# A change to a kernel

A Trainium2 kernel in raw Bass. Each change is traced through the code before it is run; then its result is given, and at the end why.

## The inputs

From the reference program:

~~~python
kernel_name = 'mk_perceiver_d1_seqx_r4_843d24'
~~~

The reference program's inputs, by name, type and shape:

~~~text
x: float32 [32, 64, 256]
ctx_768: float32 [32, 1601, 192]
L0_xattn_Wq: float32 [256, 1024]
L0_xattn_Wkv: float32 [192, 2048]
L0_xattn_Wproj: float32 [1024, 256]
L0_xattn_bproj: float32 [256]
L0_attn_W_in: float32 [1024, 256]
L0_attn_conv_w: float32 [512, 4]
L0_attn_conv_b: float32 [512]
L0_attn_W_xproj: float32 [33, 512]
L0_attn_A_log: float32 [16]
L0_attn_D_param: float32 [512]
L0_attn_W_out: float32 [256, 512]
L0_ffn_gW1: float32 [256, 256]
L0_ffn_gb1: float32 [256]
L0_ffn_gW2: float32 [8, 256]
L0_ffn_gb2: float32 [8]
L0_ffn_eW1: float32 [8, 1024, 256]
L0_ffn_eb1: float32 [8, 1024]
L0_ffn_eW2: float32 [8, 256, 1024]
L0_ffn_eb2: float32 [8, 256]
~~~

## The kernel

This version passes the check below. Parts that the changes do not touch are left out, as marked.

~~~python
from contextlib import ExitStack
import numpy as np
import concourse.bass as bass
from concourse import mybir
F32 = mybir.dt.float32
F16 = mybir.dt.float16
ALU = mybir.AluOpType
ACT = mybir.ActivationFunctionType
AX_X = mybir.AxisListType.X
P = 128
B, T, C = 32, 64, 256
J, CTX = 1601, 192
H, DK = 16, 64
HP = H // 2
PAIR_TOK = 2 * T
NPAIR = B // 2
# ... lines 17 to 21 left out
EPS = 1e-5
DI, DS, DC = 512, 16, 4
# ... lines 24 to 30 left out
class LayerNorm:
    def __init__(self, nc, ctx, tag, X, ident, psum, xT, nhalf, xn=None):
        def sb(name, shape):
            return ctx.enter_context(nc.sbuf_tensor(f"{tag}_{name}", shape, F32))
        def sem(name):
            return ctx.enter_context(nc.semaphore(f"{tag}_{name}"))
        self.X, self.ident, self.psum, self.xT, self.nhalf = X, ident, psum, xT, nhalf
        self.stats = sb("stats", [P, NPAIR, 6])
        self.diff = sb("diff", [P, NPAIR])
        self.var = sb("var", [P, NPAIR])
        self.mean = sb("mean", [P, NPAIR])
        self.rstd = sb("rstd", [P, NPAIR])
        self.xn = xn if xn is not None else sb("xn", [P, NPAIR, C])
        self.stats_done = sem("stats_done")
        self.var_done = sem("var_done")
        self.rstd_done = sem("rstd_done")
# ... lines 47 to 49 left out
        self.kept = sem("kept")
    def statistics(self, dve):
        st = self.stats
        with dve.Fori(0, NPAIR // 8) as i:
            for u in range(8):
                n = i * 8 + u
                dve.bn_stats(st[:, bass.ds(n, 1), :].rearrange("p a s -> p (a s)"),
                             self.X[:, bass.ds(n, 1), :].rearrange("p a c -> p (a c)")).then_inc(self.stats_done, 1)
        dve.wait_ge(self.stats_done, NPAIR)
        dve.tensor_tensor(self.diff[:, :], st[:, :, 1], st[:, :, 4], ALU.subtract).then_inc(self.stats_done, 1)
        dve.tensor_tensor(self.mean[:, :], st[:, :, 1], st[:, :, 4], ALU.add).then_inc(self.stats_done, 1)
        dve.tensor_tensor(self.var[:, :], st[:, :, 2], st[:, :, 5], ALU.add).then_inc(self.stats_done, 1)
        dve.wait_ge(self.stats_done, NPAIR + 1)
        dve.scalar_tensor_tensor(self.rstd[:, :], self.diff[:, :], 0.25, self.diff[:, :], ALU.mult,
                                 ALU.mult).then_inc(self.stats_done, 1)
        dve.wait_ge(self.stats_done, NPAIR + 4)
        dve.tensor_scalar(self.mean[:, :], self.mean[:, :], 0.5, None, ALU.mult).then_inc(self.stats_done, 1)
        dve.scalar_tensor_tensor(self.diff[:, :], self.var[:, :], 1.0 / C, self.rstd[:, :], ALU.mult,
                                 ALU.add).then_inc(self.stats_done, 1)
        dve.wait_ge(self.stats_done, NPAIR + 6)
        dve.tensor_scalar(self.var[:, :], self.diff[:, :], EPS, None, ALU.add).then_inc(self.var_done, 1)
    def vector(self, dve):
        self.statistics(dve)
        dve.wait_ge(self.rstd_done, 1)
        for n in range(NPAIR):
            dve.tensor_scalar(self.xn[:, n, :], self.X[:, n, :], self.mean[:, n:n + 1], self.rstd[:, n:n + 1],
                              ALU.subtract, ALU.mult).then_inc(self.normed, 1)
    def gpsimd(self, pool):
        pool.wait_ge(self.var_done, 1)
        pool.tensor_tensor(self.rstd[:, :], self.var[:, :], self.nhalf[:, :], ALU.pow).then_inc(self.rstd_done, 1)
    def turn(self, pe, g):
        pe.wait_ge(self.normed, 2 * g + 2)
        if g >= 4:
            pe.wait_ge(self.kept, g - 3)
# ... lines 84 to 88 left out
    def keep(self, act, g):
        act.wait_ge(self.turned, g + 1)
        act.activation(self.xT[:, :, 2 * g * P:(2 * g + 2) * P].rearrange("p k (n t) -> p k n t", n=2),
                       bank(self.psum, 4 + g % 4).rearrange("p (n k t) -> p k n t", n=2, k=2),
                       ACT.Copy).then_inc(self.kept, 1)
    def tensor(self, pe):
        for g in range(NPAIR // 2):
            self.turn(pe, g)
    def scalar(self, act):
        for g in range(NPAIR // 2):
# ... lines 99 to 101 left out
        half = Q0[:, :, :, :].rearrange("p s b n -> p (s b n)")
# ... lines 103 to 127 left out
def build(nc, a, out):
    with ExitStack() as top:
        def sem(name):
            return top.enter_context(nc.semaphore(name))
        def tensor_in(ctx):
            def sb(name, shape, dt=F32):
                return ctx.enter_context(nc.sbuf_tensor(name, shape, dt))
            return sb
        sb = tensor_in(top)
        psum = top.enter_context(nc.psum_tensor("psum", [P, 8 * 512], F32))
        X = sb("X", [P, NPAIR, C])
        ident = sb("ident", [P, P])
        nhalf = sb("nhalf", [P, NPAIR])
        xT = sb("xT", [P, 2, B * T + 2 * PAIR_TOK])
        XS = nc.dram_tensor("x_rows", (B * T, C), F32, kind="Internal").ap()
        with ExitStack() as mid:
            Q0 = tensor_in(mid)("Q0", [P, 4, 2, H * T], F16)
            ss = StateSpaceWeights(Q0, sem)
            attention(nc, a, sem, tensor_in, psum, X, ident, nhalf, xT, Q0, ss)
            state_space(nc, a, sem, tensor_in, psum, X, ident, nhalf, xT, XS, ss)
        experts(nc, a, out, sem, tensor_in, psum, X, ident, nhalf, xT)
# ... lines 149 to 155 stand in the diff
        qT = sb("qT", [P, HP, 2, PAIR_TOK], F16)
        Q = [Q0, sb("Q1", [P, 4, 2, H * T], F16)]
        yN = [sb(f"yN{i}", [P, JN, 2 * CTX], F16) for i in range(2)]
        yT = [sb(f"yT{i}", [P, 3, J + 1], F16) for i in range(2)]
        JH = 801
        PIECES, RING = 8, 3
        stage = [sb(f"stage{i}", [P, JH]) for i in range(RING)]
        prob = sb("prob", [P, J])
        ph = sb("ph", [P, JN * P], F16)
        pl = sb("pl", [P, JN * P], F16)
        hT = [sb(f"hT{i}", [P, JN, P], F16) for i in range(2)]
        lT = [sb(f"lT{i}", [P, JN, P], F16) for i in range(2)]
        Olo = sb("Olo", [P, CTX])
        Oh = [sb(f"Oh{i}", [P, 3 * P], F16) for i in range(2)]
        OT = sb("OT", [P, HP, 2, 3, P], F16)
        R = [sb(f"R{i}", [P, 2, 4, PAIR_TOK], F16) for i in range(2)]
        mx = sb("mx", [P, 4])
        nb = sb("nb", [P, 2])
        den = sb("den", [P, 4])
        rden = sb("rden", [P, 4])
        bpr = sb("bpr", [P, C])
# ... lines 177 to 188 stand in the diff
        psS = psum[:, 0:2048]
        psP = bank(psum, 4, C)
        psT = bank(psum, 5)
        psO = bank(psum, 6)
        psM = bank(psum, 7)
        wk_flat = WkD[:, :, :, :, :].rearrange("p w g h n -> p w (g h n)")
        CUTS = HP // 2
        def fold_bank(n):
            return bank(psum, 4 + n % 3).rearrange("p (g c) -> p g c", c=C)
# ... lines 198 to 231 left out
        NT = 16 * NPAIR
        BEHIND = 2
        def place(G):
            p, t = divmod(G, 16)
            b, tt = divmod(t, HP)
# ... lines 237 to 241 left out
        def half_cols(part):
            return slice(0, JH) if part % 2 == 0 else slice(JH, J)
        block = ctx.enter_context(nc.Block())
        @block.sync
        def _(sp):
            def load(K):
                be, part = divmod(K, PIECES)
                s, done = stage[K % RING], loaded[K % RING]
# ... lines 250 to 252 left out
                if part < 2:
                    cols = half_cols(part)
                    sp.dma_start(s[:, 0:cols.stop - cols.start], yt[0:P, cols]).then_inc(done, 16)
                elif part < 4:
                    cols = half_cols(part)
                    sp.dma_start(s[0:C1, 0:cols.stop - cols.start], yt[P:CTX, cols]).then_inc(done, 16)
                    sp.dma_start(s[C1:P, 0:cols.stop - cols.start], yt[P:CTX, cols]).then_inc(done, 16)
                elif part < 7:
                    m = 4 * (part - 4)
# ... lines 262 to 274 stand in the diff
            sp.dma_start(Wpr, a["Wproj"].rearrange("(g p) n -> p g n", p=P)).then_inc(wpr_in, 16)
# ... lines 276 to 281 stand in the diff
            def turn_o(G):
                p, t, b, tt = place(G)
                sp.wait_ge(o_kept, G + 1)
                if p:
                    sp.wait_ge(valued, 2 * (p - 1) + tt // 4 + 1)
                sp.dma_start_transpose(OT[:, tt, b, :, :], Oh[G % 2][:, :]).then_inc(o_turned[G % 2], 16)
            for G in range(NT + BEHIND + 1):
# ... lines 289 to 300 left out
                elif G < NT - 4:
                    if G == B * PIECES - PIECES - 2:
                        sp.wait_ge(scored, 2 * 16 * (NPAIR - 1))
# ... lines 304 to 307 left out
        def _(pool):
            def cut(K):
# ... lines 310 to 313 left out
                if be >= 2 and part == 0:
                    pool.wait_ge(scored, 2 * HP * (be - 1))
                if be >= 2 and part == 4:
                    pool.wait_ge(summed, HP * (be - 1))
                pool.wait_ge(loaded[K % RING], loaded_by(K))
                if part < 4:
                    cols = half_cols(part)
                    v = s[:, 0:cols.stop - cols.start]
                    if part < 2:
                        pool.tensor_copy(T_[:, 0, cols], v).then_inc(hi_cut, 1)
                        pool.wait_ge(hi_cut, K + 1)
                        pool.tensor_tensor(T_[:, 2, cols], v, T_[:, 0, cols], ALU.subtract).then_inc(piece_cut, 1)
                    else:
                        pool.tensor_copy(T_[:, 1, cols], v).then_inc(hi_cut, 1)
                        pool.wait_ge(hi_cut, K + 1)
                        pool.tensor_tensor(T_[0:C1, 1, cols], v[0:C1, :], T_[0:C1, 1, cols], ALU.subtract).then_inc(piece_cut, 1)
                else:
                    m, w, r = 4 * (part - 4), (4, 4, 4, 1)[part - 4], JR if part == 7 else P
                    v = s[0:r, 0:w * CTX].rearrange("p (m c) -> p m c", c=CTX)
                    pool.tensor_copy(N_[0:r, m:m + w, 0:CTX], v).then_inc(hi_cut, 1)
# ... lines 334 to 341 stand in the diff
            for G in range(NT):
                p, t = divmod(G, 16)
                if t == 8:
                    if p == 0:
# ... lines 346 to 373 stand in the diff
                    for h2 in range(2):
                        for w in range(2):
                            ins = pe.matmul(ps[:, (2 * c + h2) * P:(2 * c + h2 + 1) * P],
                                            WkD[:, w, g, h2, c * P:(c + 1) * P], qT[:, g, h2, :],
                                            start=(w == 0), stop=(w == 1))
                ins.then_inc(qk_done, 1)
            def score(G):
                p, t, b, tt = place(G)
                if tt == 0:
                    pe.wait_ge(piece_cut, PIECES * (G // HP) + 4)
                if t == 0:
                    pe.wait_ge(qk_lo, HP * (p + 1))
                if G:
                    pe.wait_ge(expd, G)
                for c in range(4):
                    lo, hi = 512 * c, min(J, 512 * (c + 1))
                    for n, (q, y) in enumerate([(0, 0), (1, 1), (0, 2), (2, 0), (3, 1)]):
                        ins = pe.matmul(psS[:, lo:hi], Q[p % 2][:, q, b, tt * P:(tt + 1) * P],
                                        yT[b][:, y, lo:hi], start=(n == 0), stop=(n == 4))
                    if c in (1, 3):
                        ins.then_inc(scored, 1)
            def gather(G):
                b = G // HP % 2
                if G % HP == 0:
                    pe.wait_ge(piece_cut, PIECES * (G // HP + 1))
# ... lines 399 to 409 left out
            def values(n):
                p, half = divmod(n, 2)
                for i in range(2):
                    pe.wait_ge(o_turned[i], 8 * (16 * p + HP + 4 * half + 4))
                for j in range(4):
                    g = 4 * half + j
                    for i, (s, w, part) in enumerate([(0, 0, 0), (2, 0, 0), (0, 1, 0), (1, 0, 1), (1, 1, 1)]):
                        for h2 in range(2):
                            cols = slice(h2 * DK, h2 * DK + DK)
                            ins = pe.matmul(psM[cols, j * P:(j + 1) * P].rearrange("p (b t) -> p b t", b=2),
                                            Wv16[:, w, g, part, cols], OT[:, g, :, s, cols], start=(i == 0), stop=(i == 4))
                ins.then_inc(valued, 1)
            def project(n):
# ... lines 423 to 426 left out
                for j in range(4):
                    for m, (o, w) in enumerate([(0, 0), (0, 1), (1, 0)]):
# ... lines 429 to 431 left out
            def turn_rows(g):
                pe.wait_ge(ln.normed, 2 * g + 2)
                for n in range(2):
                    for k in range(2):
                        ins = pe.transpose(psM[:, (2 * n + k) * P:(2 * n + k + 1) * P], xn[:, n, k * P:(k + 1) * P], ident[:, :])
                ins.then_inc(ln.turned, 1)
            def turn_next(g):
                pe.wait_ge(ln2.normed, 2 * g + 2)
                if g == 0:
                    pe.wait_ge(expd, NT)
                if g >= 4:
                    pe.wait_ge(ln2.kept, g - 3)
# ... lines 444 to 448 left out
                ins.then_inc(ln2.turned, 1)
            def fold(n):
# ... lines 451 to 456 left out
                for j in range(2):
# ... lines 458 to 460 left out
                    else:
                        for s in range(2):
                            pe.matmul(ps[:, j, 0:P], WvS[:, g, s, :], ident[:, :], start=(s == 0), stop=(s == 1))
                        for h2 in range(2):
                            cols = slice(h2 * DK, h2 * DK + DK)
                            for rows in (slice(0, C1), slice(C1, P)):
                                ins = pe.matmul(ps[rows, j, P + h2 * DK:P + h2 * DK + DK], WvS[:, g, 2, cols], ident[:, cols],
                                                start=True, stop=True)
# ... lines 469 to 477 stand in the diff
                if g in (0, 3):
                    pe.wait_ge(q_kept, g // 3 + 1)
                if g >= 4:
                    pe.wait_ge(qk_lo, g - 3)
                qk_group(g, bank(psum, (2 + g) % 4))
            for G in range(NT + BEHIND + 5):
# ... lines 484 to 495 left out
                if t == 4 and p:
                    if p + 1 < NPAIR:
                        pe.wait_ge(qk_lo, HP * (p + 1) + 2)
# ... lines 499 to 501 left out
                if t == 5 and p:
                    project(2 * p - 1)
                if t == 12 and p % 2 == 0 and p + 2 < NPAIR:
                    pe.wait_ge(qk_lo, HP * (p + 2))
                    turn_rows(p // 2 + 1)
                if t == 15 and G < NT:
# ... lines 508 to 514 stand in the diff
                if t in STEPS and p + 1 < NPAIR:
# ... lines 516 to 522 stand in the diff
                        pe.wait_ge(q_kept, 2 * p + 2 + i)
                    else:
                        pe.wait_ge(qk_lo, HP * (p + 1) + i - 2)
                        if t == 5 and p:
                            pe.wait_ge(r_kept, 2 * p)
                    if i < 2:
                        q_half(p + 1, i)
# ... lines 530 to 532 left out
        def _(act):
            def q_copy(n, ps=psM):
                half = n % 2
                act.wait_ge(q_done, n + 1)
                for h2 in range(2):
                    rows = slice(DK * h2, DK * h2 + DK)
                    ins = act.activation(qT[rows, 4 * half:4 * half + 4, h2, :], ps[rows, :].rearrange("p (g t) -> p g t", g=4),
                                         ACT.Copy)
                ins.then_inc(q_hi, 1)
            def qk_high(n, ps=psM):
                p, g = divmod(n, HP)
                act.wait_ge(qk_done, n + 1)
                for c in range(2):
                    ins = act.activation(Q[p % 2][:, c, :, 2 * g * T:(2 * g + 2) * T].rearrange("p b (h t) -> p h b t", h=2),
                                         ps[:, 2 * c * P:(2 * c + 2) * P].rearrange("p (h b t) -> p h b t", h=2, b=2),
                                         ACT.Copy)
# ... lines 549 to 555 left out
            def sum_low(G):
                act.wait_ge(summed, G + 1)
                act.wait_ge(recip, G + 1)
                act.activation(Olo[:, :], psO[:, CTX:2 * CTX], ACT.Copy, scale=rden[:, G % 4:G % 4 + 1]).then_inc(olo_kept, 1)
            def o_high(G):
# ... lines 561 to 563 left out
                act.activation(Oh[G % 2][:, 0:CTX], psT[:, 0:CTX], ACT.Copy).then_inc(o_hi, 1)
            def r_high(n):
                act.wait_ge(valued, n + 1)
                if n >= 2:
                    act.wait_ge(projected, n - 1)
                act.activation(R[n % 2][:, 0, :, :], psM.rearrange("p (g t) -> p g t", g=4), ACT.Copy).then_inc(r_hi, 1)
            def keep_next(g):
                act.wait_ge(ln2.turned, g + 1)
                act.activation(xT[:, :, 2 * g * P:(2 * g + 2) * P].rearrange("p k (n t) -> p k n t", n=2),
# ... lines 573 to 586 stand in the diff
                q_copy(half, bank(psum, half))
            for g in range(HP):
                qk_high(g, bank(psum, (2 + g) % 4))
            for G in range(NT + BEHIND + 5):
                p, t = divmod(G, 16)
                if G < NT:
                    exponentials(G)
# ... lines 594 to 604 left out
                if t == 12 and p % 2 == 0 and p + 2 < NPAIR:
# ... lines 606 to 608 left out
                if t in STEPS and p + 1 < NPAIR:
# ... lines 610 to 612 left out
                    else:
                        qk_high(HP * (p + 1) + i - 2)
        @block.vector
        def _(dve):
            def q_low(n, ps=psM):
                half = n % 2
                dve.wait_ge(q_hi, n + 1)
                for h2 in range(2):
                    rows, other = slice(DK * h2, DK * h2 + DK), slice(DK - DK * h2, P - DK * h2)
                    ins = dve.tensor_tensor(qT[other, 4 * half:4 * half + 4, h2, :], ps[rows, :].rearrange("p (g t) -> p g t", g=4),
                                            qT[rows, 4 * half:4 * half + 4, h2, :], ALU.subtract)
                ins.then_inc(q_kept, 1)
            def qk_low(n, ps=psM):
                p, g = divmod(n, HP)
                dve.wait_ge(qk_hi, n + 1)
                for c in range(2):
                    hi, lo = (Q[p % 2][:, s, :, 2 * g * T:(2 * g + 2) * T].rearrange("p b (h t) -> p h b t", h=2)
                              for s in (c, 2 + c))
                    ins = dve.tensor_tensor(lo, ps[:, 2 * c * P:(2 * c + 2) * P].rearrange("p (h b t) -> p h b t", h=2, b=2),
                                            hi, ALU.subtract)
                ins.then_inc(qk_lo, 1)
            def maximum(G):
                m = 2 * (G % 2)
                for n, (lo, hi) in enumerate([(0, 1024), (1024, J)]):
                    dve.wait_ge(scored, 2 * G + n + 1)
                    dve.tensor_reduce(mx[:, m + n:m + n + 1], psS[:, lo:hi], AX_X, ALU.max).then_inc(maxed, 1)
                dve.wait_ge(maxed, 2 * G + 2)
                dve.tensor_scalar(nb[:, G % 2:G % 2 + 1], mx[:, m:m + 1], mx[:, m + 1:m + 2], -SCALE,
                                  ALU.max, ALU.mult).then_inc(biased, 1)
# ... lines 642 to 649 left out
            def normalise(G):
# ... lines 651 to 653 left out
                dve.scalar_tensor_tensor(psT[:, 0:CTX], psO[:, 0:CTX], rden[:, G % 4:G % 4 + 1], Olo[:, :], ALU.mult,
                                         ALU.add).then_inc(normed, 1)
            def o_low(G):
                o = Oh[G % 2]
                dve.wait_ge(o_hi, G + 1)
                dve.tensor_tensor(o[:, CTX:2 * P], psT[:, P:CTX], o[:, P:CTX], ALU.subtract)
                dve.tensor_tensor(o[:, 2 * P:], psT[:, 0:P], o[:, 0:P], ALU.subtract).then_inc(o_kept, 1)
            def r_low(n):
                dve.wait_ge(r_hi, n + 1)
                dve.tensor_tensor(R[n % 2][:, 1, :, :], psM.rearrange("p (g t) -> p g t", g=4), R[n % 2][:, 0, :, :],
                                  ALU.subtract).then_inc(r_kept, 1)
# ... lines 665 to 689 stand in the diff
                    pair = 2 * g + n
                    dve.tensor_scalar(xn[:, n, :], X[:, pair, :], ln.mean[:, pair:pair + 1], ln.rstd[:, pair:pair + 1],
                                      ALU.subtract, ALU.mult).then_inc(ln.normed, 1)
            def wk_low(g):
                w = slice(512 * g, 512 * g + 512)
                dve.wait_ge(wk_hi, g // 4 + 1)
                dve.tensor_tensor(wk_flat[:, 1, w], Wk32[:, w], wk_flat[:, 0, w], ALU.subtract).then_inc(wk_lo, 1)
            def fold_low(n):
                dve.wait_ge(wvp_hi, n + 1)
                dve.tensor_tensor(folded(1, n), fold_bank(n), folded(0, n), ALU.subtract).then_inc(wvp_kept, 1)
            dve.memset(nhalf[:, :], -0.5).then_inc(half_set, 1)
# ... lines 701 to 710 stand in the diff
            for g in range(HP):
                qk_low(g, bank(psum, (2 + g) % 4))
            for G in range(NT + BEHIND + 5):
                p, t = divmod(G, 16)
                if G < NT:
                    maximum(G)
# ... lines 717 to 720 left out
                if G == NT + 1:
                    dve.wait_ge(ln2.rstd_done, 1)
# ... lines 723 to 726 left out
                if G == NT + 3:
                    next_rows(range(8, NPAIR - 1))
                if BEHIND <= G < NT + BEHIND:
                    normalise(G - BEHIND)
                if G < 2:
                    for n in range(CUTS * G, CUTS * G + CUTS):
                        fold_low(n)
                if t == 4 and p:
# ... lines 735 to 742 stand in the diff
                        q_low(2 * p + 2 + i)
                    else:
                        qk_low(HP * (p + 1) + i - 2)
                if t == 6 and p:
                    dve.wait_ge(projected, 2 * p)
                    dve.wait_ge(x_biased, p)
                    dve.tensor_tensor(X[:, p - 1, :], psP, X[:, p - 1, :], ALU.add).then_inc(x_added, 1)
# ... lines 750 to 759 stand in the diff
    x_by_step = sem("x_by_step")
    x_stored = sem("x_stored")
    Dp, eA, ss_in = ss.Dp, ss.eA, ss.loaded
    GB = P // DS
    NG = B // GB
    GT = GB * T
# ... lines 766 to 768 left out
    with ExitStack() as ctx:
        sb = tensor_in(ctx)
        xD = sb("xD", [P, KD, B * T])
        zs = sb("zs", [P, KD, B * T])
        Xtm = sb("Xtm", [P, NG * TB, DI], F16)
        ABC = sb("ABC", [P, 3, NG, T])
        sel = sb("sel", [P, 8, P], F16)
        sel_in = sem("sel_in")
        ea_ready = sem("ea_ready")
        with ExitStack() as cs:
# ... lines 779 to 784 left out
            x16 = sbs("x16", [P, KD, TB, 2, 8 * GB], F16)
# ... lines 786 to 802 left out
            def _(sp):
                sp.dma_start(XS.rearrange("(n p) c -> p n c", p=P), X[:, :, :]).then_inc(x_stored, 16)
                by_batch = a["sel"].rearrange("(h t b) s m -> h b t s m", h=2, b=GB)
                for h in range(2):
                    for b in range(GB):
                        lo = 64 * h + 8 * b
                        sp.dma_start(sel[lo:lo + 8, :, :], by_batch[h, b]).then_inc(sel_in, 16)
                sp.wait_ge(x_stored, 16)
                rows = XS.rearrange("(b q j) c -> j b q c", q=T // 4, j=4)
                for j in range(4):
                    sp.dma_start(X[32 * j:32 * j + 32, :, :], rows[j]).then_inc(x_by_step, 16)
            def low(engine, g, tiles):
                engine.wait_ge(x_hi, g + 1)
                for k in tiles:
                    v = x16[:, k, :, :, :].rearrange("p c h (b t) -> p h b c t", b=GB)
                    ins = engine.tensor_tensor(v[:, 1], xs[g % 2][:, k, :].rearrange("p (b c t) -> p b c t", b=GB, c=TB),
                                               v[:, 0], ALU.subtract)
                ins.then_inc(x_lo, 1)
            @block.tensor
            def _(pe):
                def project(g, m):
# ... lines 824 to 829 left out
                    for k in (2, 3, 0, 1):
                        if m == 0 and g >= 2 and k == 0:
                            pe.wait_ge(xd_kept, g - 1)
                        for half in range(2):
                            ins = pe.matmul(bank(psum, 4 * m + k),
                                            Win[:, half, (4 * m + k) * P:(4 * m + k + 1) * P],
                                            xT[:, half, g * GT:(g + 1) * GT], start=(half == 0), stop=(half == 1))
                    ins.then_inc(in_done, 1)
                def turn(g, q):
                    half = bank(psum, 1 + q % 3).bitcast(F16)
# ... lines 840 to 855 left out
                def spread_dbl(first, last):
                    cols = slice(first * T, last * T)
                    for q in range(3):
                        for b in range(GB):
                            lo = (GB - 1 - b) * DS
                            ins = pe.matmul(psum[:, 2048 + q * NG * T + first * T:2048 + q * NG * T + last * T],
                                            spread[:, q, lo:lo + P], xd[:, first:last, b, :], start=(b == 0), stop=(b == GB - 1))
# ... lines 863 to 883 left out
            def _(act):
# ... lines 885 to 887 left out
                def copy_x(g):
# ... lines 889 to 891 left out
                    act.activation(xpad[:, :, :, DC - 1:],
                                   psum[:, 0:2048].rearrange("p (k b t) -> p k b t", k=KD, b=GB),
                                   ACT.Copy).then_inc(x_copied, 1)
                copy_x(0)
                for g in range(NG + 1):
# ... lines 897 to 900 left out
                    if g:
                        for q in range(4):
                            act.wait_ge(x_turned, 4 * (g - 1) + q + 1)
                            act.activation(Xtm[:, (g - 1) * TB + 2 * q:(g - 1) * TB + 2 * q + 2, :].rearrange("p a c -> p (a c)"),
                                           bank(psum, 1 + q % 3).bitcast(F16), ACT.Copy).then_inc(xtm_kept, 1)
                        act.wait_ge(xd_done, g)
                        act.activation(xd[:, g - 1, :, :].rearrange("p b t -> p (b t)"), psum[0:XR, 0:GT],
                                       ACT.Copy).then_inc(xd_kept, 1)
# ... lines 909 to 933 left out
            def _(dve):
                dve.wait_ge(ss_in, 128)
                for g in range(NG):
# ... lines 937 to 939 left out
                    for k in range(KD):
                        dve.tensor_scalar(xc[:, k, :].rearrange("p (b t) -> p b t", b=GB), xpad[:, k, :, DC - 1:],
                                          cw[:, k, DC - 1:DC], cb[:, k:k + 1], ALU.mult, ALU.add).then_inc(taps, 1)
                    for j in range(DC - 1):
                        if j == 1 and g:
                            low(dve, g - 1, (2, 3))
                        for k in range(KD):
                            dve.wait_ge(taps, 16 * g + 4 * j + k + 1)
                            v = xc[:, k, :].rearrange("p (b t) -> p b t", b=GB)
                            dve.scalar_tensor_tensor(v, xpad[:, k, :, j:j + T], cw[:, k, j:j + 1], v, ALU.mult,
                                                     ALU.add).then_inc(taps, 1)
# ... lines 951 to 955 left out
                    dve.tensor_tensor(xs[g % 2][:, :, :], xc[:, :, :], xs[g % 2][:, :, :], ALU.mult).then_inc(xs_done, 1)
# ... lines 957 to 965 left out
        h2 = [sb(f"h2_{g}", [P, DI]) for g in range(NG)]
# ... lines 967 to 998 left out
        def _(dve):
# ... lines 1000 to 1038 left out
            def own_c(f):
# ... lines 1040 to 1042 left out
                dve.tensor_tensor(lc, ABC[:, 1, :, 4 * f:4 * f + 4][:, :, :, None].to_broadcast([P, NG, 4, GB]),
                                  m8[:, :][:, None, None, :].to_broadcast([P, NG, 4, GB]), ALU.mult).then_inc(lc_done, 1)
            def gate(f):
                z = zs[:, :, :].rearrange("p k (g b t) -> p (k g) t b", g=NG, t=T)[:, :, 4 * f:4 * f + 4, :]
                dve.wait_ge(y_turned, f + 1)
                dve.tensor_tensor(z, psT.rearrange("p (k t b) -> p k t b", t=4, b=GB), z, ALU.mult).then_inc(gated, 1)
            def add(p):
# ... lines 1050 to 1052 left out
                dve.tensor_tensor(X[:, p, :], psW(p), X[:, p, :], ALU.add).then_inc(x2_added, 1)
            own_c(0)
            own_c(1)
            for t in range(T):
                f = t // 4
                for g in range(NG):
                    dve.wait_ge(u_done, NG * t + g + 1)
                    dve.wait_ge(h1_done, NG * t + g + 1)
                    dve.scalar_tensor_tensor(h2[g][:, :], psU[g], Bb[:, g, t:t + 1], h1[g][:, :], ALU.mult,
                                             ALU.add).then_inc(h2_done, 1)
# ... lines 1063 to 1072 left out
        def _(act):
# ... lines 1074 to 1079 left out
            def copy_sums(f):
# ... lines 1081 to 1083 left out
                act.activation(ysb[f % 2][:, :], psY[f % 2], ACT.Copy).then_inc(ysb_kept, 1)
# ... lines 1085 to 1093 left out
        def _(pool):
# ... lines 1095 to 1098 left out
            def through(i, g):
# ... lines 1100 to 1103 left out
                pool.tensor_tensor(o, z, x, ALU.add).then_inc(y_ready, 1)
# ... lines 1105 to 1166 left out
def experts(nc, a, out, sem, tensor_in, psum, X, ident, nhalf, xT):
    NQ = T // 4
    with ExitStack() as ctx:
        sb = tensor_in(ctx)
# ... lines 1171 to 1218 left out
        def cut(pool, st, j):
# ... lines 1220 to 1223 left out
            hi, lo = (v[st % 2][:, 4 * j:4 * j + 4, :].rearrange("p (k u) n -> p k (u n)", k=2) for v in (whi, wlo))
            pool.tensor_copy(hi, wrow).then_inc(hi_cut, 1)
            pool.wait_ge(hi_cut, n + 1)
            pool.tensor_tensor(lo, wrow, hi, ALU.subtract).then_inc(lo_cut, 1)
# ... lines 1228 to 1235 left out
        def keep_rows(act, st, j):
# ... lines 1237 to 1240 left out
            act.activation(wrow, psW.rearrange("p (k n) -> p k n", k=2), ACT.Copy).then_inc(row_kept, 1)
        with ExitStack() as cs:
# ... lines 1243 to 1255 left out
            ln = LayerNorm(nc, cs, "ln3", X, ident, psum, xT, nhalf, xn)
            block = cs.enter_context(nc.Block())
            @block.sync
            def _(sp):
# ... lines 1260 to 1262 left out
                with nc.allow_non_contiguous_dma(reason="small parameters"):
                    sp.dma_start(gb1[:, :], a["gb1"].rearrange("(k p) -> p k", p=P)).then_inc(w_small, 16)
                    for q in range(4):
                        sp.dma_start(gb2[32 * q:32 * q + 32, :],
                                     a["gb2"].rearrange("(e o) -> e o", o=1)[:, None, :].to_broadcast([E, 4, 1])).then_inc(w_small, 16)
                for q in range(3):
                    sp.dma_start(eb1r[32 * q:32 * q + 32, :], a["eb1"][:, None, :].to_broadcast([E, 4, DFF])).then_inc(w_small, 16)
                    sp.dma_start(eb2r[32 * q:32 * q + 32, :], a["eb2"][:, None, :].to_broadcast([E, 4, C])).then_inc(w_small, 16)
# ... lines 1271 to 1273 left out
            def _(pool):
                ln.gpsimd(pool)
                pool.wait_ge(w_small, 16 * 13)
                for m in range(2):
                    pool.tensor_copy(gW2w[:, m, :].rearrange("p (q e a) -> p q e a", q=4, e=E),
                                     gW2[:, m, :][:, None, :, None].to_broadcast([P, 4, E, 4])).then_inc(wide, 1)
# ... lines 1280 to 1284 left out
            def _(dve):
                ln.vector(dve)
                dve.wait_ge(w_small, 16 * 13)
                dve.tensor_reduce(first[:, :], ident[:, :].rearrange("p (g a) -> p a g", a=4), AX_X, ALU.add).then_inc(eb_done, 1)
# ... lines 1289 to 1291 left out
                dve.tensor_tensor(eb1s[64:96, :], eb1r[64:96, :], eb1s[64:96, :], ALU.subtract).then_inc(eb_done, 1)
                dve.tensor_tensor(eb2s[64:96, :], eb2r[64:96, :], eb2s[64:96, :], ALU.subtract).then_inc(eb_done, 1)
                for n in range(8):
                    c, m = divmod(n, 2)
                    dve.wait_ge(gate_relu, n + 1)
                    dve.tensor_reduce(hs[:, m, 16 * c:16 * c + 16], Hr[n % 4].rearrange("p (t b) -> p t b", b=B), AX_X,
                                      ALU.add).then_inc(gate_sum, 1)
                dve.wait_ge(g_mm, 1)
                dve.tensor_scalar(g32[:, :], psum[:, 1024:1024 + T], 1.0 / B, gb2[:, 0:1], ALU.mult,
                                  ALU.add).then_inc(g_step, 1)
# ... lines 1302 to 1304 left out
                dve.tensor_tensor(glo[:, :], g32[:, :], ghi[:, :], ALU.subtract).then_inc(g_step, 1)
                dve.wait_ge(g_step, 3)
                for g, cut in enumerate((ghi, glo)):
                    dve.tensor_tensor(Gbd[g][:, :, :], cut[:, :][:, :, None].to_broadcast([P, T, 4]),
                                      first[:, :][:, None, :].to_broadcast([P, T, 4]), ALU.mult).then_inc(g_step, 1)
            @block.tensor
            def _(pe):
                for g in range(4):
                    ln.turn(pe, g)
                for c in range(4):
                    pe.wait_ge(ln.kept, 2 * c + 2)
# ... lines 1316 to 1370 left out
        def mixed_out(st, u):
            s, cols = st % 4, slice(16 * u, 16 * u + 16)
# ... lines 1373 to 1378 left out
        def _(sp):
# ... lines 1380 to 1383 left out
            for q in range(0, NQ, 4):
                sp.wait_ge(added, 8 * (FT - 1) + q // 2 + 2)
                for j in range(4):
                    sp.dma_start(to[j][:, q:q + 4, :], X[32 * j:32 * j + 32, q:q + 4, :]).then_inc(stored, 16)
# ... lines 1388 to 1481 left out
        def _(act):
            def keep_mixed(st, v):
                act.wait_ge(mixed, 4 * st + v + 1)
                act.activation(mixed_out(st, 2 * v), mixed_in(0), ACT.Copy).then_inc(kept_even, 1)
            def keep_pre(ob, G):
# ... lines 1487 to 1489 left out
                act.activation(hpre[G % 2][:, :], apply_bank(G), ACT.Copy).then_inc(hpre_kept, 1)
# ... lines 1491 to 1510 left out
        def _(dve):
# ... lines 1512 to 1514 left out
            def add(ob, Q):
# ... lines 1516 to 1519 left out
                dve.tensor_tensor(x, apply_bank(4 + Q), x, ALU.add).then_inc(added, 1)
            def gate_rows(q):
                rows = slice(32 * q, 32 * q + 32)
                dve.tensor_scalar(Gexp[rows, :, :], (ghi, glo, ghi)[q][rows, :][:, :, None].to_broadcast([32, T, B]),
                                  first[rows, 0:1], None, ALU.mult).then_inc(g_rows, 1)
# ... lines 1525 to 1535 left out
def kernel(**inputs):
# ... lines 1537 to 1542 left out
    WkS = np.zeros((2, DK, HP, 2, 2 * P), np.float32)
    WvS = np.zeros((2, DK, HP, 3, P), np.float32)
    for h2 in range(2):
# ... lines 1546 to 1584 left out
~~~

## The check

Each version is built for the chip and then run in the instruction-level simulator with its race detector on. The run must end, and the outputs must be finite and agree with the reference within bounds. A version can fail by a data race, a semaphore race, a deadlock, NaN or inf, wrong values, a read of memory that it has not written, or a refusal by the build. The simulator fills memory that was never written with NaN and refuses most reads of bytes that still belong to an earlier tile.

## Change 1, to the kernel above

~~~diff
--- before.py
+++ after.py
@@ -149,7 +149,8 @@
 def attention(nc, a, sem, tensor_in, psum, X, ident, nhalf, xT, Q0, ss):
     with ExitStack() as ctx:
         sb = tensor_in(ctx)
-        Wq = sb("Wq", [P, 2, H * DK])
+        Wq16 = sb("Wq16", [P, 2, 2, H * DK], F16)
+        xh = sb("xh", [P, 2, 2, 2 * PAIR_TOK], F16)
         WkD = sb("WkD", [P, 2, HP, 2, 2 * P], F16)
         Wv16 = sb("Wv16", [P, 2, HP, 2, P], F16)
         Wp16 = sb("Wp16", [P, 2, HP, C], F16)
@@ -177,12 +178,14 @@
         Wk32 = Q[1][:, :, :, :].rearrange("p s b n -> p (s b n)").bitcast(F32)
         WvS = Wk32[:, 0:HP * 3 * P].rearrange("p (g s n) -> p g s n", g=HP, s=3)
         Wpr = yN[1][:, :, :].rearrange("p n c -> p (n c)")[:, 0:2 * HP * C].bitcast(F32).rearrange("p (g c) -> p g c", g=HP)
+        Wq32 = OT[:, :, :, :, :].rearrange("p g b s n -> p (g b s n)").bitcast(F32)[:, 0:2 * H * DK].rearrange("p (k n) -> p k n", k=2)
         xn = xT[:, :, B * T:]
         ln = LayerNorm(nc, ctx, "ln1", X, ident, psum, xT, nhalf, xn)
         ln2 = LayerNorm(nc, ctx, "ln2", X, ident, psum, xT, nhalf, xn)
         XN2 = [v.bitcast(F32)[:, 0:9 * C].rearrange("p (n c) -> p n c", c=C)
                for v in (yN[0][:, :, :].rearrange("p n c -> p (n c)"), yT[0][:, :, :].rearrange("p s j -> p (s j)"))]
-        x_in, w_in, wk_in, bias_in = sem("x_in"), sem("w_in"), sem("wk_in"), sem("bias_in")
+        x_in, x_rest, w_in, wk_in, bias_in = sem("x_in"), sem("x_rest"), sem("w_in"), sem("wk_in"), sem("bias_in")
+        wq_hi, wq_lo, rows_hi, rows_kept = sem("wq_hi"), sem("wq_lo"), sem("rows_hi"), sem("rows_kept")
         half_set, wk_hi, wk_lo, x_biased = sem("half_set"), sem("wk_hi"), sem("wk_lo"), sem("x_biased")
         wpr_in, wvs_in = sem("wpr_in"), sem("wvs_in")
         wvp_done, wvp_hi, wvp_kept = sem("wvp_done"), sem("wvp_hi"), sem("wvp_kept")
@@ -262,13 +265,15 @@
                     sp.dma_start(s[:, 0:4 * CTX].rearrange("p (m c) -> p m c", c=CTX), yn[:, m:m + 4, :]).then_inc(done, 16)
                 else:
                     sp.dma_start(s[0:JR, 0:CTX], a["ctxR"][be]).then_inc(done, 16)
-            sp.dma_start(X[:, :, :], a["x"].rearrange("(n p) c -> p n c", p=P)).then_inc(x_in, 16)
+            rows = a["x"].rearrange("(n p) c -> p n c", p=P)
+            sp.dma_start(X[:, 0:2, :], rows[:, 0:2, :]).then_inc(x_in, 16)
+            sp.dma_start(Wq32, a["Wq"].rearrange("(k p) n -> p k n", p=P)).then_inc(w_in, 16)
             sp.dma_start(ident[:, :], a["ident"]).then_inc(x_in, 16)
             Wk4 = Wk32.rearrange("p (g h n) -> p g h n", g=HP, h=2)
-            for h2 in range(2):
-                for rows in (slice(0, DK), slice(DK, P)):
-                    sp.dma_start(Wk4[rows, :, h2, :], a["WkS"][h2 * DK:(h2 + 1) * DK, :, h2, :]).then_inc(wk_in, 16)
-            sp.dma_start(Wq[:, :, :], a["Wq"].rearrange("(k p) n -> p k n", p=P)).then_inc(w_in, 16)
+            for g in (0, 4):
+                for h2 in range(2):
+                    sp.dma_start(Wk4[:, g:g + 4, h2, :], a["WkS"][h2 * DK:(h2 + 1) * DK, g:g + 4, h2, :][None, :, :, :]
+                                 .to_broadcast([2, DK, 4, 2 * P])).then_inc(wk_in, 16)
             for K in range(RING):
                 load(K)
             sp.dma_start(bpr[:, :], a["bproj"].partition_broadcast(P)).then_inc(bias_in, 16)
@@ -276,6 +281,7 @@
             load(RING)
             sp.wait_ge(wk_lo, HP)
             sp.dma_start(WvS, a["WvS"]).then_inc(wvs_in, 16)
+            sp.dma_start(X[:, 2:, :], rows[:, 2:, :]).then_inc(x_rest, 16)
             for K in range(RING + 1, PIECES + 2):
                 load(K)
             sp.wait_ge(pad_set, 2)
@@ -334,8 +340,10 @@
                     pool.wait_ge(hi_cut, K + 1)
                     pool.tensor_tensor(N_[0:r, m:m + w, CTX:], v, N_[0:r, m:m + w, 0:CTX], ALU.subtract).then_inc(piece_cut, 1)
             pool.wait_ge(half_set, 1)
-            ln.gpsimd(pool)
-            pool.wait_ge(wk_lo, HP)
+            def factor(norm, n, cols):
+                pool.wait_ge(norm.var_done, n)
+                pool.tensor_tensor(norm.rstd[:, cols], norm.var[:, cols], nhalf[:, cols], ALU.pow).then_inc(norm.rstd_done, 1)
+            factor(ln, 1, slice(0, 2))
             for K in range(PIECES):
                 cut(K)
             cut(PIECES)
@@ -346,28 +354,26 @@
                         pool.wait_ge(bias_in, 16)
                     pool.wait_ge(ln.normed, 2 * (p // 2) + 2)
                     pool.tensor_tensor(X[:, p, :], X[:, p, :], bpr[:, :], ALU.add).then_inc(x_biased, 1)
+                if G == 6:
+                    factor(ln, 2, slice(2, NPAIR))
                 if G == NT - 6:
-                    pool.wait_ge(ln2.var_done, 1)
-                    pool.tensor_tensor(ln2.rstd[:, 0:NPAIR - 1], ln2.var[:, 0:NPAIR - 1], nhalf[:, 0:NPAIR - 1],
-                                       ALU.pow).then_inc(ln2.rstd_done, 1)
+                    factor(ln2, 1, slice(0, NPAIR - 1))
                 pool.wait_ge(hi_kept, G + 1)
                 if G:
                     pool.wait_ge(lo_turned, 16 * G)
                 pool.tensor_tensor(pl[:, 0:J], prob[:, :], ph[:, 0:J], ALU.subtract).then_inc(lo_kept, 1)
                 if G + PIECES + 1 < B * PIECES:
                     cut(G + PIECES + 1)
-            pool.wait_ge(ln2.var_done, 2)
-            pool.tensor_tensor(ln2.rstd[:, NPAIR - 1:], ln2.var[:, NPAIR - 1:], nhalf[:, NPAIR - 1:],
-                               ALU.pow).then_inc(ln2.rstd_done, 1)
+            factor(ln2, 2, slice(NPAIR - 1, NPAIR))
         @block.tensor
         def _(pe):
             def q_half(pair, half, ps=psM):
                 for g in range(4):
-                    for k in range(2):
+                    for n, (w, x, k) in enumerate([(0, 0, 0), (0, 0, 1), (0, 1, 0), (0, 1, 1), (1, 0, 0), (1, 0, 1)]):
                         ins = pe.matmul(ps[:, g * P:(g + 1) * P],
-                                        Wq[:, k, (4 * half + g) * P:(4 * half + g + 1) * P],
-                                        xT[:, k, pair * PAIR_TOK:(pair + 1) * PAIR_TOK],
-                                        start=(k == 0), stop=(k == 1))
+                                        Wq16[:, w, k, (4 * half + g) * P:(4 * half + g + 1) * P],
+                                        xh[:, x, k, pair % 2 * PAIR_TOK:(pair % 2 + 1) * PAIR_TOK],
+                                        start=(n == 0), stop=(n == 5))
                 ins.then_inc(q_done, 1)
             def qk_group(g, ps=psM):
                 for c in range(2):
@@ -469,9 +475,9 @@
                 ins.then_inc(wvp_done, 1)
             pe.wait_ge(x_in, 32)
             turn_rows(0)
-            pe.wait_ge(ln.kept, 1)
-            pe.wait_ge(w_in, 16)
+            pe.wait_ge(rows_kept, 1)
             for half in range(2):
+                pe.wait_ge(wq_lo, half + 1)
                 q_half(0, half, bank(psum, half))
             for g in range(HP):
                 pe.wait_ge(wk_lo, g + 1)
@@ -508,7 +514,7 @@
                     if p + 1 < NPAIR:
                         pe.wait_ge(qk_lo, HP * (p + 2))
                         if p % 2 == 0 and p + 2 < NPAIR:
-                            pe.wait_ge(ln.kept, p // 2 + 2)
+                            pe.wait_ge(rows_kept, p // 2 + 2)
                     else:
                         pe.wait_ge(r_kept, 2 * p)
                     values(2 * p)
@@ -516,7 +522,7 @@
                     i = STEPS.index(t)
                     if i == 0:
                         pe.wait_ge(qk_lo, HP * (p + 1))
-                        pe.wait_ge(ln.kept, (p + 1) // 2 + 1)
+                        pe.wait_ge(rows_kept, (p + 1) // 2 + 1)
                         if p:
                             pe.wait_ge(r_kept, 2 * p - 1)
                     elif i < 3:
@@ -573,14 +579,18 @@
                                bank(psum, g % 4).rearrange("p (n k t) -> p k n t", n=2, k=2), ACT.Copy).then_inc(ln2.kept, 1)
             def keep_rows(g):
                 act.wait_ge(ln.turned, g + 1)
-                act.activation(xT[:, :, 2 * g * P:(2 * g + 2) * P].rearrange("p k (n t) -> p k n t", n=2),
-                               psM.rearrange("p (n k t) -> p k n t", n=2, k=2), ACT.Copy).then_inc(ln.kept, 1)
+                act.activation(xh[:, 0, :, :].rearrange("p k (n t) -> p k n t", n=2),
+                               psM.rearrange("p (n k t) -> p k n t", n=2, k=2), ACT.Copy).then_inc(rows_hi, 1)
             def fold_high(n):
                 act.wait_ge(wvp_done, n + 1)
                 act.activation(folded(0, n), fold_bank(n), ACT.Copy).then_inc(wvp_hi, 1)
-            act.wait_ge(wk_in, 64)
+            act.wait_ge(w_in, 16)
+            for half in range(2):
+                w = slice(512 * half, 512 * half + 512)
+                act.activation(Wq16[:, 0, :, w], Wq32[:, :, w], ACT.Copy).then_inc(wq_hi, 1)
             for half in range(2):
                 w = slice(2048 * half, 2048 * half + 2048)
+                act.wait_ge(wk_in, 32 * half + 32)
                 act.activation(wk_flat[:, 0, w], Wk32[:, w], ACT.Copy).then_inc(wk_hi, 1)
             keep_rows(0)
             for half in range(2):
@@ -665,25 +675,37 @@
             def next_stats(pair):
                 dve.wait_ge(x_added, pair + 1)
                 dve.bn_stats(ln2.stats[:, pair, :], X[:, pair, :]).then_inc(ln2.stats_done, 1)
-            def next_factors(cols, done):
-                st = ln2.stats
-                diff, var, mean, rstd = (v[:, cols] for v in (ln2.diff, ln2.var, ln2.mean, ln2.rstd))
-                dve.wait_ge(ln2.stats_done, done)
-                dve.tensor_tensor(diff, st[:, cols, 1], st[:, cols, 4], ALU.subtract).then_inc(ln2.stats_done, 1)
-                dve.tensor_tensor(mean, st[:, cols, 1], st[:, cols, 4], ALU.add).then_inc(ln2.stats_done, 1)
-                dve.tensor_tensor(var, st[:, cols, 2], st[:, cols, 5], ALU.add).then_inc(ln2.stats_done, 1)
-                dve.wait_ge(ln2.stats_done, done + 1)
-                dve.scalar_tensor_tensor(rstd, diff, 0.25, diff, ALU.mult, ALU.mult).then_inc(ln2.stats_done, 1)
-                dve.wait_ge(ln2.stats_done, done + 4)
-                dve.tensor_scalar(mean, mean, 0.5, None, ALU.mult).then_inc(ln2.stats_done, 1)
-                dve.scalar_tensor_tensor(diff, var, 1.0 / C, rstd, ALU.mult, ALU.add).then_inc(ln2.stats_done, 1)
-                dve.wait_ge(ln2.stats_done, done + 6)
-                dve.tensor_scalar(var, diff, EPS, None, ALU.add).then_inc(ln2.var_done, 1)
+            def factors(norm, cols, done):
+                st = norm.stats
+                diff, var, mean, rstd = (v[:, cols] for v in (norm.diff, norm.var, norm.mean, norm.rstd))
+                dve.wait_ge(norm.stats_done, done)
+                dve.tensor_tensor(diff, st[:, cols, 1], st[:, cols, 4], ALU.subtract).then_inc(norm.stats_done, 1)
+                dve.tensor_tensor(mean, st[:, cols, 1], st[:, cols, 4], ALU.add).then_inc(norm.stats_done, 1)
+                dve.tensor_tensor(var, st[:, cols, 2], st[:, cols, 5], ALU.add).then_inc(norm.stats_done, 1)
+                dve.wait_ge(norm.stats_done, done + 1)
+                dve.scalar_tensor_tensor(rstd, diff, 0.25, diff, ALU.mult, ALU.mult).then_inc(norm.stats_done, 1)
+                dve.wait_ge(norm.stats_done, done + 4)
+                dve.tensor_scalar(mean, mean, 0.5, None, ALU.mult).then_inc(norm.stats_done, 1)
+                dve.scalar_tensor_tensor(diff, var, 1.0 / C, rstd, ALU.mult, ALU.add).then_inc(norm.stats_done, 1)
+                dve.wait_ge(norm.stats_done, done + 6)
+                dve.tensor_scalar(var, diff, EPS, None, ALU.add).then_inc(norm.var_done, 1)
             def next_rows(pairs):
                 for pair in pairs:
                     dve.tensor_scalar(XN2[pair // 9][:, pair % 9, :], X[:, pair, :], ln2.mean[:, pair:pair + 1],
                                       ln2.rstd[:, pair:pair + 1], ALU.subtract, ALU.mult).then_inc(ln2.normed, 1)
+            def row_stats(pairs):
+                for pair in pairs:
+                    dve.bn_stats(ln.stats[:, pair, :], X[:, pair, :]).then_inc(ln.stats_done, 1)
+            def rows_low(g):
+                dve.wait_ge(rows_hi, g + 1)
+                hi, lo = (xh[:, h, :, :].rearrange("p k (n t) -> p k n t", n=2) for h in range(2))
+                dve.tensor_tensor(lo, psM.rearrange("p (n k t) -> p k n t", n=2, k=2), hi, ALU.subtract).then_inc(rows_kept, 1)
+            def wq_low(half):
+                w = slice(512 * half, 512 * half + 512)
+                dve.wait_ge(wq_hi, half + 1)
+                dve.tensor_tensor(Wq16[:, 1, :, w], Wq32[:, :, w], Wq16[:, 0, :, w], ALU.subtract).then_inc(wq_lo, 1)
             def normal_rows(g):
+                dve.wait_ge(ln.rstd_done, 2 if g else 1)
                 if g:
                     dve.wait_ge(ln.turned, g)
                 for n in range(2):
@@ -701,10 +723,15 @@
             dve.memset(ph[:, J:], 0.0).then_inc(pad_set, 1)
             dve.memset(pl[:, J:], 0.0).then_inc(pad_set, 1)
             dve.wait_ge(x_in, 32)
-            ln.statistics(dve)
-            dve.wait_ge(ln.rstd_done, 1)
+            row_stats(range(2))
+            factors(ln, slice(0, 2), 2)
+            wq_low(0)
             normal_rows(0)
-            for g in range(HP):
+            wq_low(1)
+            for g in range(4):
+                wk_low(g)
+            rows_low(0)
+            for g in range(4, HP):
                 wk_low(g)
             q_low(0, bank(psum, 0))
             q_low(1, bank(psum, 1))
@@ -735,8 +762,16 @@
                     r_low(2 * p - 1)
                 if t == 11 and p % 2 == 0 and p + 2 < NPAIR:
                     normal_rows(p // 2 + 1)
+                if t == 12 and p % 2 == 0 and p + 2 < NPAIR:
+                    rows_low(p // 2 + 1)
                 if t == 15 and G < NT:
                     r_low(2 * p)
+                if 2 <= G < 6:
+                    if G == 2:
+                        dve.wait_ge(x_rest, 16)
+                    row_stats(range(4 * G - 6, min(4 * G - 2, NPAIR)))
+                    if G == 5:
+                        factors(ln, slice(2, NPAIR), NPAIR + 6)
                 if t in STEPS and p + 1 < NPAIR:
                     i = STEPS.index(t)
                     if i < 2:
@@ -750,10 +785,10 @@
                 if t == 7 and 0 < p < NPAIR:
                     next_stats(p - 1)
                 if G == NT - 8:
-                    next_factors(slice(0, NPAIR - 1), NPAIR - 1)
+                    factors(ln2, slice(0, NPAIR - 1), NPAIR - 1)
                 if G == NT + 6:
                     next_stats(NPAIR - 1)
-                    next_factors(slice(NPAIR - 1, NPAIR), NPAIR + 6)
+                    factors(ln2, slice(NPAIR - 1, NPAIR), NPAIR + 6)
                     dve.wait_ge(ln2.rstd_done, 2)
                     next_rows(range(NPAIR - 1, NPAIR))
 def state_space(nc, a, sem, tensor_in, psum, X, ident, nhalf, xT, XS, ss):
~~~

### Trace

1. The diff, hunk by hunk.
   - Allocations: `Wq` goes; `Wq16` (F16) and `xh` (F16, one group of two pairs) come.
   - Views and semaphores: `Wq32` lies over `OT`; new are `x_rest`, `wq_hi`, `wq_lo`, `rows_hi`, `rows_kept`.
   - sync: X is loaded in two parts, `Wq32` early, and the Wk load is cut by g in (0, 4), still on `wk_in`; X[:, 2:] comes after the `wk_lo` wait.
   - gpsimd: `factor` replaces `ln.gpsimd`; `pool.wait_ge(wk_lo, HP)` goes; ln's second factor runs at G == 6.
   - tensor: `q_half` takes six F16 products; its waits move to `wq_lo` and `rows_kept`.
   - scalar: `keep_rows` writes `xh[:, 0]`; Wq is cut; `wk_in` is awaited at 32, then 64.
   - vector: `factors`, `row_stats`, `rows_low`, `wq_low` are added, with statistics at G = 2 to 5.

2. Space. `Wq` took 8192 bytes, `Wq16` 2·2·1024·2 = 8192, `xh` 2·2·256·2 = 2048. The outer tiles are X 16384, ident 512, nhalf 64, xT 18432, Q0 16384, together 51776. Attention adds 8192 + 2048 + 16384 + 8192 + 8192 = 43008 down to `Wp16`, then qT 4096, Q1 16384, yN 19968 (13 blocks), yT 19224, stage 9612, prob 6404, ph and pl 6656, hT and lT 13312, Olo 768, Oh 1536, OT 12288, R 4096, the small ones 56, bpr 1024. The two norms have 1280. The sum is 211488 bytes, against about 208 KiB usable. Rounding each tile to 32 bytes would cost about 225 more. The printed allocations fit, closely.

3. Does `Wq32` fit and die in time? OT holds 8·2·3·128 = 6144 F16, or 3072 F32; 2048 are used. Its first overwrite is `turn_o(0)` after `sp.wait_ge(o_kept, G + 1)`. The DVE raises `o_kept` long after `wq_low(1)`, and `wq_low` waits on `wq_hi`, so the ACT reads precede too. `act.wait_ge(w_in, 16)` covers the single DMA that writes it. No conflict.

4. First norm. `x_in` reaches 32 only from X[:, 0:2] and ident, both required. `row_stats(range(2))` brings `stats_done` to 2; `factors` adds 3 + 1 + 2 = 6, making 8. At G = 2, 3, 4, 5 the pairs are 2..5, 6..9, 10..13, 14..15: 14 more, 22 = NPAIR + 6, exactly the second `done`. All these increments come from one in-order engine.

5. Could the bias addition reach X before its statistics? Pool adds to pair 0 at G = 8, pair 1 at 24, pair 2 at 40. The last waits for `ln.normed` 4, which `normal_rows(1)` supplies after the statistics; pairs 0 and 1 wait for 2. `dve.wait_ge(x_rest, 16)` stands before any use of the later pairs. Columns 0:2 and 2:16 of `rstd` are disjoint between DVE scratch and Pool result.

6. Is there a cycle through Pool? At G == 6 Pool waits for `var_done` 2, raised by DVE at its G = 5. DVE's work to G = 5 needs Pool results for earlier tiles only; the pieces for `score(8)` are cut by Pool's G = 3. On SP, `x_rest` follows the wait for `wk_lo` 8; DVE's wk_low calls need ACT copies whose DMAs are already issued. `rows_low(0)` needs `keep_rows(0)`, which needs both ACT Wk copies and the PE turn, and the PE needs only `x_in` and normed 2. Nothing waits backwards.

7. The removed Pool wait on `wk_lo`: the early cuts write yT[0], yN[0], then yT[1]; Wk32 is Q[1] and WkD is separate. Cut 12, into yN[1] where Wpr lies, happens at Pool's G = 3. Lines 310 to 313 are left out, but `wk_lo` says nothing about Wpr readers anyway. The removed wait guarded none of the printed bytes.

8. `xh` is reused every two pairs. For p = 0, t = 12, PE waits for `qk_lo` 16 before `turn_rows(1)`; all q products of pair 1 are then finished, so overwriting `xh` through `keep_rows(1)` and `rows_low(1)` is safe. Pair 2 waits for `rows_kept` 2, and so on up to p = 12 for group 7. psM: `values(2p)` at t = 15 waits for `rows_kept` p//2 + 2, after ACT's and then DVE's read. The two readers follow one another through `rows_hi`.

9. Operands of `q_half`: F16 on both sides, 128 columns each, k and n agreeing, six products with start at n = 0 and stop at 5. wlo·xlo is dropped, a small term. `wq_lo` half + 1 covers the 512 columns used. The values look right.

10. The Wk load. Four DMAs are issued on SP with no wait among them: (g 0, h2 0), (0, 1), (4, 0), (4, 1), each `.then_inc(wk_in, 16)`. Before, ACT awaited 64, all of them. Now it has `act.wait_ge(wk_in, 32 * half + 32)`, so 32 for the first half. Columns 0..2047 of Wk32 are g = 0..3, the work of the first two DMAs. Does 32 mean those two have landed?

11. It does not. By the Trainium skill's DMA page, a DMA's 16 counts come from engines that finish independently, completion is not FIFO per issuing engine, and for k below 16 the sequencer posts 16 − k at once. The source's slowest dim here is 2 (`to_broadcast([2, DK, 4, 2 * P])`), so if that shape is kept k is at most 2 and 14 counts arrive at issue. Four issued DMAs then give 56 before any data has landed. Even with k = 16, increments of the g = 4 pair can fill the 32. The same page asks for one semaphore per in-flight slot, as `loaded[K % RING]` has.

12. So the wait for 32 can be met by different increments, and ACT's read of Wk32[:, 0:2048] is then unordered with the DMA writes. No other wait on ACT before that copy covers `wk_in`; `w_in` is another DMA's. The second wait, 64, is the full total and sound.

13. Shapes of these loads: 2·64·4·256 elements against 128·4·256, the split-partition form that `eb1r` already uses with a broadcast. The extra dimension leaves a small question about the build.

14. Weighing: the tight but fitting space and the four-dimensional load are minor risks. The first half's wait on a shared semaphore with four DMAs in flight is a fault present in every build, reached at the start of the ACT program. A data race on Wk32 follows from it, but the ambiguous wait comes first. A semaphore race is expected.

Verdict before the run: it fails with a semaphore race (chance of passing: 13 in 100).

### Result

The version was refused by the build.

~~~text
ValueError: Unable to balance aps with more than 3 dims for APs Q1 and in_WkS with shapes [128, 4, 1, 256] and [2, 64, 4, 256]; aps [[4096, 128], [512, 4], [1, 1], [1, 256]] and [[0, 2], [4096, 64], [512, 4], [1, 256]]
  line 1617, in kernel: build(nc, a, out)
  line 146, in build: attention(nc, a, sem, tensor_in, psum, X, ident, nhalf, xT, Q0, ss)
  line 248, in attention: @block.sync
  line 275, in _: sp.dma_start(Wk4[:, g:g + 4, h2, :], a["WkS"][h2 * DK:(h2 + 1) * DK, g:g + 4, h2, :][None, :, :, :]
~~~

## Trying a fix

The build cannot balance the access patterns of the Wk load: Q1 has shape [128, 4, 1, 256], in_WkS has [2, 64, 4, 256]. The change's `[None, :, :, :].to_broadcast([2, DK, 4, 2 * P])` puts a step of 0 before the 64 rows, so the source's four dims [0, 2], [4096, 64], [512, 4], [1, 256] cannot merge into three. A repair can load rows 0:64 and 64:128 separately, as the kernel did before, still cut by g. Hidden behind this is the slip of steps 10 to 12: both g halves count on one `wk_in`, and `32 * half + 32` does not tell whose increments arrived. Each half can therefore get its own semaphore, awaited at the full total of its four DMAs, 64. The row loop must not rebind `rows`, which the later X load uses.

~~~diff
--- before.py
+++ after.py
@@ -185,5 +185,6 @@
         XN2 = [v.bitcast(F32)[:, 0:9 * C].rearrange("p (n c) -> p n c", c=C)
                for v in (yN[0][:, :, :].rearrange("p n c -> p (n c)"), yT[0][:, :, :].rearrange("p s j -> p (s j)"))]
-        x_in, x_rest, w_in, wk_in, bias_in = sem("x_in"), sem("x_rest"), sem("w_in"), sem("wk_in"), sem("bias_in")
+        x_in, x_rest, w_in, bias_in = sem("x_in"), sem("x_rest"), sem("w_in"), sem("bias_in")
+        wk_in = [sem(f"wk_in{i}") for i in range(2)]
         wq_hi, wq_lo, rows_hi, rows_kept = sem("wq_hi"), sem("wq_lo"), sem("rows_hi"), sem("rows_kept")
         half_set, wk_hi, wk_lo, x_biased = sem("half_set"), sem("wk_hi"), sem("wk_lo"), sem("x_biased")
@@ -273,6 +274,7 @@
             for g in (0, 4):
                 for h2 in range(2):
-                    sp.dma_start(Wk4[:, g:g + 4, h2, :], a["WkS"][h2 * DK:(h2 + 1) * DK, g:g + 4, h2, :][None, :, :, :]
-                                 .to_broadcast([2, DK, 4, 2 * P])).then_inc(wk_in, 16)
+                    for lo in (0, DK):
+                        sp.dma_start(Wk4[lo:lo + DK, g:g + 4, h2, :],
+                                     a["WkS"][h2 * DK:(h2 + 1) * DK, g:g + 4, h2, :]).then_inc(wk_in[g // 4], 16)
             for K in range(RING):
                 load(K)
@@ -591,5 +593,5 @@
             for half in range(2):
                 w = slice(2048 * half, 2048 * half + 2048)
-                act.wait_ge(wk_in, 32 * half + 32)
+                act.wait_ge(wk_in[half], 64)
                 act.activation(wk_flat[:, 0, w], Wk32[:, w], ACT.Copy).then_inc(wk_hi, 1)
             keep_rows(0)
~~~

Both sides of each Wk load now have shape [64, 4, 256], three dims. Two row parts times two h2 give four DMAs and 64 counts per half, so each wait stands for the whole half. One more semaphore is taken and SP issues eight Wk loads. What remains is the narrow SBUF total, an unprinted use of `wk_in`, or a later fault that the build's refusal hid; the printed waits around `xh` and the statistics look sound, so a pass is likely. Chance of passing: 80 in 100.

The patched version passed the check.

The run confirms that the patched version builds and passes the check; it was not run on a chip. The row split cures the refusal. The two semaphores close the doubtful count of steps 10 to 12, but no run tested them alone, so that race is not proven. Given up is the merged load: SP issues eight Wk DMAs instead of four. The cut by g and the early start of the first ACT copy remain.

## Why change 1 failed

The deciding rule comes from the message: after balancing, a DMA's two access patterns may have at most 3 dims. The zero-step dim cannot join the row dim, since after row 63 the source returns to its start. The rows cannot join the groups, since four groups span 4 · 512 = 2048 elements and the row step is 4096; with all eight groups they would join in the source. The groups cannot join the 256 columns because the other `h2` lies between them. Before the change, the loop over `slice(0, DK)` and `slice(DK, P)` kept the repetition out of the pattern.

On a chip. The build refuses this version, so no program exists and nothing reaches a chip.

The trace in hindsight. Step 13 saw the place and let it go: "the split-partition form that `eb1r` already uses". That likeness was assumed. `a["eb1"][:, None, :].to_broadcast([E, 4, DFF])` has three dims, E, 4 and DFF. The new load has 2, DK, 4 and 2 * P, of which none merge. The replaced loads had only 64, 8 and 256, even before any merging, so the fourth dim is new. The step noticed "the extra dimension" but compared only element totals and form.

Step 14 then called the shape a minor risk and put the semaphore first, although a refusal by the build precedes any wait.

Steps 10 to 12 hold as reasoning: the increments of the g = 4 loads are ordered neither after the wait for 32 nor after the increments that it should count. No run showed that race. The patched version does not have it: `.then_inc(wk_in[g // 4], 16)` gives each half its own semaphore, with four DMAs and a full total of 64.

The byte sum of step 2, 211488, recounts correctly.

To carry over. When a DMA's pattern gains a dim, such as a zero-step broadcast, or has a dim cut, write both access patterns as step and count, merge what truly merges, and compare the remaining dims with the builder's limit of 3. A similar load with one dim fewer is no evidence.
